# A change to a kernel

A Trainium2 kernel in Tile for eight cores. Each change is traced through the code before it is run; then its result is given, and at the end why.

## The inputs

From the reference program:

~~~python
kernel_name = 'mk_early_fusion_d1_tok_img768_r4_f5ef48'
~~~

The reference program's inputs, by name, type and shape, before any split over the cores:

~~~text
x: bfloat16 [16, 3, 224, 224]
txt: bfloat16 [16, 128, 192]
L0_tok_W: bfloat16 [192, 768]
L0_tok_b: bfloat16 [192]
L0_tok_class_token: bfloat16 [1, 192]
L0_tok_pos_embed: bfloat16 [197, 192]
L0_attn_W_qkv: bfloat16 [192, 576]
L0_attn_b_qkv: bfloat16 [576]
L0_ffn_Wg: bfloat16 [128, 192]
L0_ffn_e_bias: bfloat16 [128]
L0_ffn_W_gate_up: bfloat16 [128, 192, 928]
L0_ffn_W_down: bfloat16 [128, 464, 192]
L0_ffn_Wsg: bfloat16 [192, 928]
L0_ffn_Wsu: bfloat16 [192, 928]
L0_ffn_Wsd: bfloat16 [928, 192]
~~~

## The kernel

This version passes the check below. Parts that the changes do not touch are left out, as marked.

~~~python
import numpy as np
import ml_dtypes
# ... lines 3 to 8 stand in the diff
I32 = mybir.dt.int32
U32 = mybir.dt.uint32
ALU = mybir.AluOpType
AF = mybir.ActivationFunctionType
ALL8 = ("core_a", "core_b", "hbm")
GROUPS = [list(range(8))]
D = 192
S1 = 325
# ... lines 17 to 23 stand in the diff
PER = 16
NS = FAST * CAP
NTL = NS // 128
HS = 96
I = 464
IC = 116
FQ = NT * D // 128
HQ = FQ // 2 + 1
# ... lines 32 to 36 left out
def _pack(c, dt):
    off, o = {}, 0
    for k, v in c.items():
        off[k] = (o, v.shape[1])
        o += v.shape[1]
    return np.ascontiguousarray(np.concatenate(list(c.values()), axis=1).astype(dt)), off
def _consts():
    p = np.arange(128)
    r = np.arange(128)
    e16 = {}
    e16["id"] = np.eye(128)
    e16["ones"] = np.ones((128, 128))
    e16["rho"] = np.tile(((r % PER) * 8 + r // PER)[None, :], (128, 1))
    e16["lt"] = (r[None, :] < p[:, None]) * 1.0
    e16["ecol"] = p[:, None] * 1.0
    rows = np.zeros((128, 3, P))
    for tt in range(3):
        tok = 3 * np.arange(P) + tt
        rows[0, tt] = (tok >= 1) & (tok < 197)
        rows[1, tt] = tok == 0
    e16["brow"] = rows.reshape(128, -1)
    f16 = {}
    f16["id"] = np.eye(128)
    t = np.arange(384)[:, None]
    s = np.arange(T)[None, :]
    d = s - t
    m = np.where((d >= 0) & (t < S1) & (s < S1), 0.99 ** np.clip(d, 0, None), 0.0) / np.sqrt(192.0)
    f16["mask"] = np.concatenate([m[0:128], m[128:256, 128:], m[256:384, 256:]], axis=1)
    l16 = {}
    tri = np.zeros((128, 3, S1))
    for tt in range(3):
        tok = 3 * p[:P] + tt
        tri[:P, tt] = (tok[:, None] <= np.arange(S1)[None, :]) & (tok[:, None] < S1)
    l16["tri"] = tri.reshape(128, -1)
# ... lines 71 to 78 stand in the diff
    l32["jrow"] = np.tile(np.arange(CAP)[None, :], (128, 1))
# ... lines 80 to 93 stand in the diff
    with ExitStack() as es:
        cst = es.enter_context(tc.sbuf_pool(name="cst", bufs=1))
        wk = es.enter_context(tc.sbuf_pool(name="wk", bufs=2))
# ... lines 97 to 118 stand in the diff
        for i, dt in enumerate((BF16, F16, BF16, F32)):
            ct.append(cst.tile([128, packs[i][1]], dt, name=f"ct{i}"))
        def load_const(eng, i):
            eng.dma_start(out=ct[i][:], in_=packs[i][0][:, :])
        def const(i):
            def get(n, rows=128):
                o, w = packs[i][2][n]
                return ct[i][0:rows, o:o + w]
            return get
        CB, CH, CL, CF = (const(i) for i in range(4))
# ... lines 129 to 136 stand in the diff
        ebrow = cst.tile([128, 128], BF16, name="ebrow")
        nc.scalar.dma_start(out=ebrow[:], in_=ins["L0_ffn_e_bias"][:].unsqueeze(0).to_broadcast((128, 128)))
        bc = cst.tile([2, D], BF16, name="bc")
        nc.scalar.dma_start(out=bc[0:1], in_=ins["L0_tok_b"][:].unsqueeze(0))
        nc.scalar.dma_start(out=bc[1:2], in_=ins["L0_tok_class_token"][:, :])
        addt = []
        def load_addt(s, eng):
            a = addt[s]
            pos, txt = ins["L0_tok_pos_embed"], ins["txt"][s]
            eng.dma_start(out=a[0:65], in_=pos[0:195].rearrange("(p t) d -> p t d", t=3))
            eng.dma_start(out=a[65:66, 0:2], in_=pos[195:197].unsqueeze(0))
            eng.dma_start(out=a[65:66, 2:3], in_=txt[0:1].unsqueeze(0))
            eng.dma_start(out=a[66:108], in_=txt[1:127].rearrange("(p t) d -> p t d", t=3))
            eng.dma_start(out=a[108:109, 0:1], in_=txt[127:128].unsqueeze(0))
        for s in range(2):
            a = cst.tile([P, 3, D], BF16, name=f"addt{s}")
            addt.append(a)
            nc.vector.memset(a[96:P], 0.0)
# ... lines 155 to 168 stand in the diff
        nc.sync.dma_start(out=wg[:], in_=ins["L0_ffn_Wg"][:, :])
        load_const(nc.sync, 2)
        wsg = cst.tile([96, 2, 928], BF16, name="wsg")
        nc.sync.dma_start(out=wsg[:], in_=ins["L0_ffn_Wsg"][:, :].rearrange("(a p) d -> p a d", p=96))
        wsu = cst.tile([96, 2, 928], BF16, name="wsu")
# ... lines 174 to 181 stand in the diff
            sT.append(st)
            nc.gpsimd.memset(st[:, 1, 0:128], 0.0)
            nc.gpsimd.memset(st[:, 2, 0:256], 0.0)
        wT = cst.tile([112, 8, D], BF16, name="wT")
        nc.gpsimd.memset(wT[32:64], 0.0)
        for z in range(2):
            for half in range(2):
                pt = tr([48, 4, D], BF16)
                for ii in range(4):
                    i = half * 4 + ii + 8 * z
                    for a in range(2):
                        nc.tensor.transpose(pt[:, ii, 96 * a:96 * a + 96], wtok[:, a, i:768:16], CB("id", 96)[:, 0:96])
                dst = wT[64 * z:64 * z + 48, half * 4:half * 4 + 4, :]
                if half:
# ... lines 196 to 201 stand in the diff
        junk = cst.tile([128, 128], F32, name="junk")
        ebf = cst.tile([128, 1], F32, name="ebf")
        rho = cst.tile([128, 1], F32, name="rho")
        perm = cst.tile([128, 128], BF16, name="perm")
        eids = cst.tile([1, 128], I32, name="eids")
# ... lines 207 to 209 left out
        wgm = cst.tile([96, 2, PER], BF16, name="wgm")
        def order_experts():
            nc.vector.tensor_copy(out=ebf[:], in_=ebias[:])
            nc.vector.tensor_scalar(out=junk[:], in0=ebrow[:], scalar1=ebf[:], scalar2=None, op0=ALU.is_gt,
                                    op1=ALU.add, accum_out=gtc[:, 0:1])
            nc.vector.scalar_tensor_tensor(out=junk[:], in0=ebrow[:], scalar=ebf[:], in1=CB("lt"),
                                           op0=ALU.is_equal, op1=ALU.mult, accum_out=gtc[:, 1:2])
            nc.vector.tensor_tensor(out=rho[:], in0=gtc[:, 0:1], in1=gtc[:, 1:2], op=ALU.add)
            nc.vector.tensor_scalar(out=perm[:], in0=CB("rho"), scalar1=rho[:], scalar2=None, op0=ALU.is_equal)
            pe_ = mm([1, 128])
            nc.tensor.matmul(pe_[:], lhsT=CB("ecol"), rhs=perm[:], start=True, stop=True)
            nc.vector.tensor_copy(out=eids[:], in_=pe_[:])
            nc.vector.tensor_scalar(out=ebb[:], in0=CB("ones"), scalar1=ebf[:], scalar2=None, op0=ALU.mult)
            pb = mm([128, 128])
            nc.tensor.matmul(pb[:], lhsT=ebb[:], rhs=perm[:], start=True, stop=True)
            nc.scalar.activation(out=bias2[:], in_=pb[:], func=AF.Copy, scale=2.0)
        def order_router():
            pw = mm([96, 2, 128])
            for a in range(2):
                nc.tensor.matmul(pw[:, a, :], lhsT=wg[:, 96 * a:96 * a + 96], rhs=perm[:], start=True, stop=True)
            nc.vector.tensor_copy(out=wgT[:], in_=pw[:])
            nc.vector.tensor_copy(out=wgm[:], in_=wgT[:, :, bass.ds(pid * PER, PER)])
        def load_expert(k, gu, dn):
            e = nc.sync.value_load(eids[0:1, bass.ds(pid * PER + k, 1)], min_val=0, max_val=127)
            nc.sync.dma_start(out=gu[:], in_=ins["L0_ffn_W_gate_up"][bass.ds(e, 1)].rearrange(
                "o (a p) f -> p (o a) f", p=96))
            nc.sync.dma_start(out=dn[:], in_=ins["L0_ffn_W_down"][bass.ds(e, 1)].rearrange(
                "o (a p) f -> p (o a) f", p=IC))
        order_experts()
        hs = [cst.tile([P, 3, D], F32, name=f"h{s}") for s in range(2)]
        h2 = [cst.tile([P, 3, D], F32, name=f"h2{s}") for s in range(2)]
        rowi = [cst.tile([P, 3, ROW // 2], I32, name=f"rowt{s}") for s in range(2)]
        rowt = [r[:].bitcast(F16) for r in rowi]
        n2T = [cst.tile([96, 2, T], F16, name=f"n2T{s}") for s in range(2)]
# ... lines 244 to 249 stand in the diff
            nc.vector.tensor_scalar(out=ve[:], in0=mv[:, :, 1], scalar1=1e-5, scalar2=None, op0=ALU.add)
            rs = wk.tile([P, 3], F32, name="rs")
            nc.gpsimd.tensor_tensor(out=rs[:], in0=ve[:], in1=CF("mhalf", P), op=ALU.pow)
            return rs
        def ln_apply(src, dst, mv, rs):
            nm = wk.tile([P, 1], F32, name="nm")
            nc.vector.scalar_tensor_tensor(out=nm[:], in0=mv[:, 2, 0:1], scalar=-1.0, in1=rs[:, 2:3],
                                           op0=ALU.mult, op1=ALU.mult)
            nc.scalar.activation(out=dst[:, 2, 0:D], in_=src[:, 2, :], func=AF.Identity, scale=rs[:, 2:3], bias=nm[:])
            for t in range(2):
                nc.vector.tensor_scalar(out=dst[:, t, 0:D], in0=src[:, t, :], scalar1=mv[:, t, 0:1],
                                        scalar2=rs[:, t:t + 1], op0=ALU.subtract, op1=ALU.mult)
        def transpose_tokens(src, dst):
            for a in range(2):
# ... lines 264 to 272 stand in the diff
                pt = mm([P, D])
# ... lines 274 to 280 stand in the diff
                nc.vector.bn_stats(out=sts[:, t, :], in_=pt[:])
                nc.vector.bn_aggr(out=mv[:, t, :], in_=sts[:, t, :])
            st[s]["mv"], st[s]["rs"] = mv, ln_rsqrt(s, mv)
        def norm1(s):
            n = wk.tile([P, 3, D], F16, name="n")
# ... lines 286 to 311 stand in the diff
            qk, moff = st[s]["qk"], 0
            for tt in range(3):
                m = min(128, T - 128 * tt)
                w = T - 128 * tt
                pscore = mm([128, w])
                for a in range(2):
                    nc.tensor.matmul(pscore[0:m], lhsT=qk[:, 2 + a, 128 * tt:128 * tt + m],
                                     rhs=qk[:, a, 128 * tt:T], start=a == 0, stop=a == 1)
                nc.vector.tensor_tensor(out=sT[s][0:m, tt, 128 * tt:T], in0=pscore[0:m],
                                        in1=CH("mask", m)[:, moff:moff + w], op=ALU.mult)
                moff += w
        def mix(s):
            v = st[s]["v"]
            sts = wk.tile([P, 3, 6], F32, name="bnst")
            mv = wk.tile([P, 3, 2], F32, name="bnmv")
            for t in range(3):
                po = mm([P, D])
                for tt in range(3):
                    m = min(128, T - 128 * tt)
                    nc.tensor.matmul(po[:], lhsT=sT[s][0:m, tt, t:T:3], rhs=v[0:m, tt, :],
                                     start=tt == 0, stop=tt == 2)
                nc.vector.tensor_tensor(out=h2[s][:, t, :], in0=po[:], in1=hs[s][:, t, :], op=ALU.add)
                nc.vector.bn_stats(out=sts[:, t, :], in_=h2[s][:, t, :])
                nc.vector.bn_aggr(out=mv[:, t, :], in_=sts[:, t, :])
            st[s]["mv"], st[s]["rs"] = mv, ln_rsqrt(s, mv)
        def norm2(s):
            ln_apply(h2[s], rowt[s], st[s]["mv"], st[s]["rs"])
        def trans2(s):
            transpose_tokens(rowt[s], n2T[s])
        def logits(s):
            pl = mm([128, 3, 128])
            for t in range(3):
                for a in range(2):
                    nc.tensor.matmul(pl[0:P, t, :], lhsT=n2T[s][:, a, t:T:3], rhs=wgT[:, a, :],
                                     start=a == 0, stop=a == 1)
            th = wk.tile([P, 3, 128], F32, name="th")
            nc.scalar.activation(out=th[:], in_=pl[0:P], func=AF.Tanh, scale=0.5)
            st[s]["th"] = th
        def choose(s):
            th = st[s]["th"]
            ch = wk.tile([P, 3, 128], F32, name="ch")
            nc.vector.tensor_tensor(out=ch[:], in0=th[:], in1=bias2[0:P].unsqueeze(1).to_broadcast((P, 3, 128)),
                                    op=ALU.add)
            v8 = wk.tile([P, 3, 8], F32, name="v8")
            sel = wk.tile([P, 3, 128], BF16, name="sel")
# ... lines 357 to 360 left out
            pp = mm([128, S1])
            for t in range(3):
                nc.tensor.matmul(pp[:], lhsT=sel[:, t, :], rhs=CL("tri", P)[:, t * S1:t * S1 + S1],
                                 start=t == 0, stop=t == 2)
            if s == 0:
                nc.scalar.copy(out=Pl[:, 0:S1], in_=pp[:])
            else:
                nc.scalar.activation(out=Pl[:, S1:NT], in_=pp[:], func=AF.Identity, bias=Pl[:, S1 - 1:S1])
            sw = wk.tile([P, 3, 128], F32, name="sw")
            sm = wk.tile([P, 3], F32, name="sm")
            for t in range(3):
                nc.vector.scalar_tensor_tensor(out=sw[:, t, :], in0=th[:, t, :], scalar=1.0, in1=sel[:, t, :],
                                               op0=ALU.add, op1=ALU.mult, accum_out=sm[:, t:t + 1])
            nc.vector.tensor_scalar(out=sm[:], in0=sm[:], scalar1=2e-20, scalar2=0.4, op0=ALU.add, op1=ALU.mult)
            nc.vector.reciprocal(out=rowi[s][:, :, D // 2:D // 2 + 1].bitcast(F32), in_=sm[:].unsqueeze(2))
            nc.sync.dma_start(out=rows_my[s][0:324].rearrange("(p t) f -> p t f", t=3), in_=rowi[s][0:108])
            nc.sync.dma_start(out=rows_my[s][324:325].unsqueeze(0), in_=rowi[s][108:109, 0:1])
        wgu = [cst.tile([96, 2, 928], BF16, name=f"gu{k}") for k in range(FAST)]
# ... lines 379 to 399 stand in the diff
                                                  rearrange="R (S k) f -> S (R k) f")
            inc2 = cc.remote_dma_broadcast_einops(rview[1], rows_my[1][:].flatten(), remote_sem=cc.sems[2],
                                                  repeat="R c -> S R c")
            cc.wait_inc(cc.sems[1], inc1, acquire=[Pr[:]])
            cc.wait_inc(cc.sems[0], inc0, acquire=[rview[0]])
            cc.wait_inc(cc.sems[2], inc2, acquire=[rview[1]])
# ... lines 406 to 413 stand in the diff
                for a in range(2):
                    nc.tensor.matmul(pu[:], lhsT=wsu[:, a, IC * f:IC * f + IC], rhs=n2T[s][:, a, :],
                                     start=a == 0, stop=a == 1)
                sg = wk.tile([IC, T], BF16, name="sg")
                nc.scalar.activation(out=sg[:], in_=pg[:], func=AF.Silu)
                nc.vector.tensor_tensor(out=sint[s][:, f, :], in0=pu[:], in1=sg[:], op=ALU.mult)
# ... lines 420 to 426 stand in the diff
                nc.vector.tensor_tensor(out=base[:, t, :], in0=po[:], in1=h2[s][:, t, :], op=ALU.add)
            b = base_d[s * S1:s * S1 + S1]
            nc.sync.dma_start(out=b[0:324].rearrange("(p t) d -> p t d", t=3), in_=base[0:108])
            nc.sync.dma_start(out=b[324:325].unsqueeze(0), in_=base[108:109, 0:1])
        shared_up(0, range(0, 4))
        cnt = cst.tile([128, 1], F32, name="cnt")
        nc.vector.tensor_copy(out=cnt[:], in_=Pr[:, NT - 1:NT])
        pbase = mm([128, 1])
        nc.tensor.matmul(pbase[:], lhsT=CL("ctri"), rhs=Pr[:, NT - 1:NT], start=True, stop=True)
        lohi = cst.tile([128, 2], F32, name="lohi")
        nc.vector.tensor_copy(out=lohi[:, 0:1], in_=pbase[:])
        nc.vector.tensor_tensor(out=lohi[:, 1:2], in0=lohi[:, 0:1], in1=cnt[:], op=ALU.add)
        nc.vector.tensor_copy(out=Pg[:, NT:NT + 1], in_=CF("cval"))
        nc.vector.tensor_scalar(out=Pg[:, 0:NT], in0=Pr[:], scalar1=lohi[:, 0:1], scalar2=255.0,
# ... lines 441 to 453 stand in the diff
            for b in range(2):
                w = S1 + b
                pb = mm([nrow, w])
                nc.tensor.matmul(pb[:], lhsT=lh, rhs=Pg[:, S1 * b:S1 * b + w], start=True, stop=True)
                if on_act:
                    nc.scalar.activation(out=jk[0:nrow, b, :], in_=pb[:, 0:S1], func=AF.Sign, bias=jneg,
                                         accum_out=pidx[0:nrow, b:b + 1])
                else:
# ... lines 462 to 483 stand in the diff
        kuse = cst.tile([128, 1], F32, name="kuse")
        nc.vector.tensor_scalar(out=kuse[:], in0=cnt[:], scalar1=0.5, scalar2=None, op0=ALU.is_ge)
        kall = cst.tile([128, PER], BF16, name="kall")
        nc.vector.tensor_scalar(out=kall[:], in0=CF("kmask"), scalar1=0.5, scalar2=kuse[:], op0=ALU.is_lt,
                                op1=ALU.mult)
        pk = mm([1, PER])
        nc.tensor.matmul(pk[:], lhsT=CB("ones")[:, 0:1], rhs=kall[:], start=True, stop=True)
        krow = cst.tile([1, PER], F32, name="krow")
        nc.vector.tensor_scalar(out=krow[:], in0=pk[:], scalar1=0.5, scalar2=None, op0=ALU.is_ge)
        kmul = cst.tile([1, PER], F32, name="kmul")
        kmax = cst.tile([1, 8], F32, name="kmax")
        kone = cst.tile([1, PER], F32, name="kone")
        nc.vector.tensor_scalar(out=kone[:], in0=CF("jrow", 1)[:, 0:PER], scalar1=1.0, scalar2=None, op0=ALU.add)
        nc.vector.tensor_tensor(out=kmul[:], in0=krow[:], in1=kone[:], op=ALU.mult)
        nc.vector.max(out=kmax[:], in_=kmul[:])
# ... lines 499 to 505 stand in the diff
        ww = cst.tile([128, NTL], F32, name="ww")
        yt = cst.tile([128, NTL, D], BF16, name="yt")
        def pieces(k):
            lo, hi = k * CAP, (k + 1) * CAP
            res = []
            while lo < hi:
                m = lo // 128
                e = min(hi, (m + 1) * 128)
                res.append((m, lo - 128 * m, e - 128 * m))
                lo = e
            return res
        def gathered(m):
            xg = xi[:, m, :].bitcast(F16)
            pt = tr([96, 2, 128], F16)
            for a in range(2):
                nc.tensor.transpose(pt[:, a, :], xg[:, 96 * a:96 * a + 96], CH("id"))
            nc.vector.tensor_copy(out=xT[:, :, 128 * m:128 * m + 128], in_=pt[:])
            plg = mm([128, FAST])
# ... lines 524 to 527 left out
        def swiglu(gu, x, inter):
            for q in range(2):
                pg = mm([IC, 2, CAP])
                pu = mm([IC, 2, CAP])
                for pq, off in ((pg, 0), (pu, I)):
                    for cc_ in range(2):
                        f = off + IC * (2 * q + cc_)
                        for a in range(2):
                            nc.tensor.matmul(pq[:, cc_, :], lhsT=gu[:, a, f:f + IC], rhs=x[:, a, :],
                                             start=a == 0, stop=a == 1)
                sg = wk.tile([IC, 2, CAP], BF16, name="esg")
                nc.scalar.activation(out=sg[:], in_=pg[:], func=AF.Silu)
                nc.vector.tensor_tensor(out=inter[:, 2 * q:2 * q + 2, :], in0=pu[:], in1=sg[:], op=ALU.mult)
        def expert(k):
            inter = wk.tile([IC, 4, CAP], BF16, name="eint")
            swiglu(wgu[k], xT[:, :, k * CAP:(k + 1) * CAP], inter)
            prev = []
            o = 0
            for m, lo, hi in pieces(k):
                nc.vector.scalar_tensor_tensor(out=ww[lo:hi, m:m + 1], in0=tw[lo:hi, m, k:k + 1], scalar=1.0,
                                               in1=xi[lo:hi, m, D // 2:D // 2 + 1].bitcast(F32),
                                               op0=ALU.add, op1=ALU.mult)
                py = mm([128, D])
# ... lines 551 to 554 left out
                nc.vector.tensor_scalar(out=yt[lo:hi, m, :], in0=py[lo:hi], scalar1=ww[lo:hi, m:m + 1], scalar2=None,
                                        op0=ALU.mult)
                tk = toks[0:hi, m:m + 1] if lo == 0 else tokh[0:hi - lo, m:m + 1]
                d = nc.gpsimd.indirect_dma_start(
                    out=G[:, :], out_offset=bass.IndirectOffsetOnAxis(ap=tk, axis=0),
                    in_=yt[lo:hi, m, :], in_offset=None, compute_op=ALU.add)
# ... lines 561 to 575 stand in the diff
            dn = wk.tile([IC, 4, D], BF16, name="ldn", bufs=1)
            load_expert(k, gu, dn)
            km = wk.tile([128, 2], F32, name="km")
            nc.vector.tensor_copy(out=km[:, 0:1], in_=CF("kmask")[:, bass.ds(k, 1)])
            lh = wk.tile([128, 2], F32, name="lh")
            nc.vector.tensor_tensor(out=lh[:, 0:1], in0=lohi[:, 0:1], in1=km[:, 0:1], op=ALU.add)
            nc.vector.tensor_tensor(out=lh[:, 1:2], in0=lohi[:, 1:2], in1=km[:, 0:1], op=ALU.subtract)
            wgl = wk.tile([96, 2, 1], BF16, name="wgl")
            nc.vector.tensor_copy(out=wgl[:], in_=wgm[:, :, bass.ds(k, 1)])
            a1 = wk.tile([128, CAP], F32, name="a1")
            L = wk.tile([128, CAP], BF16, name="L")
# ... lines 587 to 603 stand in the diff
                for a in range(2):
                    nc.tensor.transpose(pt[:, a, HS * hf:HS * hf + HS],
                                        xl[:, hf, :].bitcast(F16)[:, 96 * a:96 * a + 96], CH("id", HS)[:, 0:HS])
            nc.vector.tensor_copy(out=x[:], in_=pt[:])
            inter = wk.tile([IC, 4, CAP], BF16, name="eint")
            swiglu(gu, x, inter)
            for hf in range(2):
                plg = mm([HS, 1])
                for a in range(2):
                    nc.tensor.matmul(plg[:], lhsT=x[:, a, HS * hf:HS * hf + HS], rhs=wgl[:, a, :],
                                     start=a == 0, stop=a == 1)
                t1 = wk.tile([HS, 1], F32, name="t1")
                nc.scalar.activation(out=t1[:], in_=plg[:], func=AF.Tanh, scale=0.5)
                w1 = wk.tile([HS, 1], F32, name="w1")
                nc.vector.scalar_tensor_tensor(out=w1[:], in0=t1[:], scalar=1.0,
                                               in1=xl[:, hf, D // 2:D // 2 + 1].bitcast(F32),
                                               op0=ALU.add, op1=ALU.mult)
                py = mm([HS, D])
                for f in range(4):
                    nc.tensor.matmul(py[:], lhsT=inter[:, f, HS * hf:HS * hf + HS], rhs=dn[:, f, :],
                                     start=f == 0, stop=f == 3)
                y = wk.tile([HS, D], BF16, name="y")
                nc.vector.tensor_scalar(out=y[:], in0=py[:], scalar1=w1[:], scalar2=None, op0=ALU.mult)
# ... lines 627 to 655 stand in the diff
~~~

## The check

Each version is built for the chip and then run in the instruction-level simulator with its race detector on. The run must end, and the outputs must be finite and agree with the reference within bounds. A version can fail by a data race, a semaphore race, a deadlock, NaN or inf, wrong values, a read of memory that it has not written, or a refusal by the build. The simulator fills memory that was never written with NaN and refuses most reads of bytes that still belong to an earlier tile. Tile gives a tile its slot at its first write; tiles of one tag take their slots in the order in which the code first writes them, while other ready work may be reordered; a deadlock over slots is found when the kernel is built.

## Change 1, to the kernel above

~~~diff
--- before.py
+++ after.py
@@ -3,6 +3,7 @@
 import concourse.bass as bass
 import concourse.tile as tile
 from concourse import mybir
+from concourse.replica_groups import get_cc_xor_peer_info
 F32 = mybir.dt.float32
 F16 = mybir.dt.float16
 BF16 = mybir.dt.bfloat16
@@ -17,7 +18,8 @@
 T = 327
 P = 109
 NT = 650
-NALL = 8 * NT
+OFF = 2 * NT
+NTOT = OFF + 8 * NT
 CAP = 192
 ROW = 200
 FAST = 4
@@ -71,8 +73,8 @@
     l16["ctri"] = ((p[:, None] % PER == p[None, :] % PER) & (p[:, None] // PER < p[None, :] // PER)) * 1.0
     k = np.arange(NS) // CAP
     l16["jj"] = np.where(k[None, :] == (p % PER)[:, None], np.arange(NS)[None, :] % CAP, -1.0)
-    c = np.arange(135)
-    l16["fold"] = (c[None, :] == 8 * (p % 16)[:, None] + 7) * 1.0
+    c = np.arange(67)
+    l16["fold"] = (c[None, :] == 4 * (p % 16)[:, None] + 3) * 1.0
     l32 = {}
     l32["mhalf"] = np.full((128, 3), -0.5)
     l32["kmask"] = np.where(np.arange(PER)[None, :] == (p % PER)[:, None], 0.0, 1000.0)
@@ -80,14 +82,15 @@
     slot = np.arange(NTL)[None, :] * 128 + p[:, None]
     l32["jt"] = (slot % CAP) * 1.0
     l32["jtn"] = -(slot % CAP) - 0.5
-    l32["dumpt"] = slot % CAP + float(NALL)
+    l32["dumpt"] = slot % CAP + NT + 50.0
     l32["jcol"] = np.stack([p, p + HS], axis=1) * 1.0
-    l32["dump"] = np.stack([p, p + HS], axis=1) + float(NALL)
-    l32["cval"] = (p // PER)[:, None] - 16.0
+    l32["dump"] = np.stack([p, p + HS], axis=1) + NT + 50.0
+    l32["cval"] = (p // PER)[:, None] + 2.0
     return _pack(e16, ml_dtypes.bfloat16), _pack(f16, np.float16), _pack(l16, ml_dtypes.bfloat16), _pack(l32, np.float32)
 def kernel(tc, ins, outs):
     nc = tc.nc
     out = outs[0]
+    zgap = nc.inline_tensor(np.zeros((16, 196 * 16), ml_dtypes.bfloat16), "zgap")
     packs = [(nc.inline_tensor(a, f"const{i}"), a.shape[1], o) for i, (a, o) in enumerate(_consts())]
     pid = nc.partition_id()
     from contextlib import ExitStack
@@ -97,22 +100,29 @@
         ps = es.enter_context(tc.psum_pool(name="ps", bufs=1))
         dr = es.enter_context(tc.tile_pool(name="dr", bufs=1, space=bass.MemoryType.DRAM))
         def mm(shape, dt=F32):
-            return ps.tile(shape, dt, name="mm", tag="mm", bufs=6)
+            return ps.tile(shape, dt, name="mm", tag="mm", bufs=4)
         def tr(shape, dt):
             return ps.tile(shape, dt, name="tr", tag="tr", bufs=2)
-        rows_all = dr.tile([NALL + 256, ROW // 2], I32, name="rows_all")
+        def sh(shape, dt=F32):
+            return ps.tile(shape, dt, name="sh", tag="sh", bufs=2)
+        rows_all = dr.tile([NTOT, ROW // 2], I32, name="rows_all")
         rows_my = [dr.tile([S1, ROW // 2], I32, name=f"rows_my{s}") for s in range(2)]
-        G = dr.tile([NALL + 256, D], BF16, name="G")
+        G = dr.tile([NTOT, D], BF16, name="G")
         base_d = dr.tile([NT, D], BF16, name="base_d")
         warm = cst.tile([1, 2], F32, name="warm")
         nc.vector.memset(warm[:], 0.0)
         nc.scalar.activation(out=warm[:, 1:2], in_=warm[:, 0:1], func=AF.Silu)
+        zt = cst.tile([128, 1104], BF16, name="zt")
+        nc.vector.memset(zt[:], 0.0)
         X = []
         for s in range(2):
-            xt = cst.tile([112, 16 + 196 * 16], BF16, name=f"X{s}")
+            xt = cst.tile([128, 4 * FQ], BF16, name=f"X{s}", tag=f"big{s}")
             X.append(xt)
             nc.vector.memset(xt[0:64, 0:16], 0.0)
-            nc.vector.memset(xt[32:64, 16:], 0.0)
+        def spin(n, w=512):
+            for _ in range(n):
+                pd = sh([128, w])
+                nc.tensor.matmul(pd[:], lhsT=zt[:, 0:128], rhs=zt[:, 0:w], start=True, stop=True)
         wtok = cst.tile([96, 2, 768], BF16, name="wtok")
         nc.scalar.dma_start(out=wtok[:], in_=ins["L0_tok_W"][:, :].rearrange("(a p) d -> p a d", p=96))
         ct = []
@@ -129,8 +139,9 @@
         load_const(nc.scalar, 0)
         def load_x(s):
             for c in range(3):
-                v = X[s][16 * c:16 * c + 16, 16:].rearrange("p (iy w) -> p iy w", iy=14)
+                v = X[s][16 * c:16 * c + 16, 16:3152].rearrange("p (iy w) -> p iy w", iy=14)
                 nc.sync.dma_start(out=v, in_=ins["x"][s, c].rearrange("(iy py) w -> py iy w", py=16))
+            nc.sync.dma_start(out=X[s][48:64, 16:3152], in_=zgap[:, :])
         load_x(0)
         ebias = cst.tile([128, 1], BF16, name="ebias")
         nc.scalar.dma_start(out=ebias[:], in_=ins["L0_ffn_e_bias"][:].rearrange("(p o) -> p o", o=1))
@@ -155,14 +166,9 @@
         load_addt(0, nc.scalar)
         load_x(1)
         load_addt(1, nc.sync)
-        wqkv = cst.tile([96, 2, 3 * D], BF16, name="wqkv")
-        nc.scalar.dma_start(out=wqkv[:], in_=ins["L0_attn_W_qkv"][:, :].rearrange("(a p) d -> p a d", p=96))
-        bqk = cst.tile([96, 4], BF16, name="bqk")
-        with nc.allow_non_contiguous_dma("bias columns"):
-            nc.sync.dma_start(out=bqk[:], in_=ins["L0_attn_b_qkv"][0:384].rearrange("(a p) -> p a", p=96),
-                              allow_slow_non_contiguous=True)
-        bv = cst.tile([1, D], BF16, name="bv")
-        nc.sync.dma_start(out=bv[:], in_=ins["L0_attn_b_qkv"][384:576].unsqueeze(0))
+        wqkv = cst.tile([97, 2, 3 * D], BF16, name="wqkv")
+        nc.scalar.dma_start(out=wqkv[96:97, 0], in_=ins["L0_attn_b_qkv"][:].unsqueeze(0))
+        nc.scalar.dma_start(out=wqkv[0:96], in_=ins["L0_attn_W_qkv"][:, :].rearrange("(a p) d -> p a d", p=96))
         load_const(nc.scalar, 3)
         load_const(nc.scalar, 1)
         wg = cst.tile([128, D], BF16, name="wg")
@@ -174,8 +180,11 @@
         nc.sync.dma_start(out=wsu[:], in_=ins["L0_ffn_Wsu"][:, :].rearrange("(a p) d -> p a d", p=96))
         wsd = cst.tile([IC, 8, D], BF16, name="wsd")
         nc.sync.dma_start(out=wsd[:], in_=ins["L0_ffn_Wsd"][:, :].rearrange("(a p) d -> p a d", p=IC))
-        zt = cst.tile([128, 1024], BF16, name="zt")
-        nc.gpsimd.memset(zt[:], 0.0)
+        spin(7)
+        every = [cst.tile([64, 8, FQ], BF16, name=f"every{h}") for h in range(2)]
+        nTs = [cst.tile([97, 2, T], F16, name=f"nT{s}") for s in range(2)]
+        for s in range(2):
+            nc.gpsimd.memset(nTs[s][96:97, 0], 1.0)
         sT = []
         for s in range(2):
             st = cst.tile([128, 3, T], F16, name=f"sT{s}")
@@ -196,6 +205,7 @@
                     nc.scalar.copy(out=dst, in_=pt[:])
                 else:
                     nc.vector.tensor_copy(out=dst, in_=pt[:])
+        spin(4)
         def shift(s):
             nc.vector.tensor_copy(out=X[s][64:112, 0:3144], in_=X[s][0:48, 8:3152])
         gtc = cst.tile([128, 2], F32, name="gtc")
@@ -244,6 +254,9 @@
         Pl = cst.tile([128, NT], BF16, name="Pl")
         for s in range(2):
             nc.gpsimd.memset(rowt[s][:, :, D:ROW], 0.0)
+        nc.vector.memset(every[0][:], 0.0)
+        for r in range(8):
+            nc.gpsimd.memset(every[1][:, r], 0.0)
         st = [dict() for _ in range(2)]
         def ln_rsqrt(s, mv):
             ve = wk.tile([P, 3], F32, name="ve")
@@ -264,9 +277,8 @@
                 pt = tr([96, 3, 128], F16)
                 for t in range(3):
                     nc.tensor.transpose(pt[:, t, 0:P], src[:, t, 96 * a:96 * a + 96], CH("id", P)[:, 0:P])
-                nc.scalar.copy(out=dst[:, a, :].rearrange("d (p t) -> d t p", t=3), in_=pt[:, :, 0:P])
+                nc.scalar.copy(out=dst[0:96, a, :].rearrange("d (p t) -> d t p", t=3), in_=pt[:, :, 0:P])
         def embed(s):
-            shift(s)
             sts = wk.tile([P, 3, 6], F32, name="bnst")
             mv = wk.tile([P, 3, 2], F32, name="bnmv")
             for t in range(3):
@@ -274,7 +286,7 @@
                 nc.tensor.matmul(pt[:], lhsT=CB("brow", 2)[:, t * P:t * P + P], rhs=bc[:], start=True, stop=False)
                 m = 66 if t < 2 else 65
                 for i in range(8):
-                    v = X[s][:].rearrange("q (j i) -> q j i", i=16)[:, t:t + 3 * m - 2:3, i]
+                    v = X[s][0:112, 0:3152].rearrange("q (j i) -> q j i", i=16)[:, t:t + 3 * m - 2:3, i]
                     nc.tensor.matmul(pt[0:m], lhsT=v, rhs=wT[:, i, :], start=False, stop=False)
                 nc.tensor.matmul(pt[:], lhsT=CB("id", P)[:, 0:P], rhs=addt[s][:, t, :], start=False, stop=True)
                 nc.scalar.copy(out=hs[s][:, t, :], in_=pt[:])
@@ -286,26 +298,28 @@
             ln_apply(hs[s], n, st[s]["mv"], st[s]["rs"])
             st[s]["n"] = n
         def trans1(s):
-            nT = wk.tile([96, 2, T], F16, name="nT")
-            transpose_tokens(st[s]["n"], nT)
-            st[s]["nT"] = nT
+            transpose_tokens(st[s]["n"], nTs[s])
         def qkv(s):
-            nT = st[s]["nT"]
+            nT = nTs[s]
             qk = wk.tile([96, 4, T], F16, name="qk")
-            for g in (0, 2, 1, 3):
+            for n, g in enumerate((0, 2, 1, 3)):
                 pq = mm([96, T])
                 for a in range(2):
-                    nc.tensor.matmul(pq[:], lhsT=wqkv[:, a, 96 * g:96 * g + 96], rhs=nT[:, a, :],
+                    kk = 97 - a
+                    nc.tensor.matmul(pq[:], lhsT=wqkv[0:kk, a, 96 * g:96 * g + 96], rhs=nT[0:kk, a, :],
                                      start=a == 0, stop=a == 1)
-                nc.scalar.activation(out=qk[:, g, :], in_=pq[:], func=AF.Identity, bias=bqk[:, g:g + 1])
+                if n % 2 == 1:
+                    nc.vector.tensor_copy(out=qk[:, g, :], in_=pq[:])
+                else:
+                    nc.scalar.copy(out=qk[:, g, :], in_=pq[:])
             v = wk.tile([128, 3, D], F16, name="v")
             for tt in range(3):
                 m = min(128, T - 128 * tt)
                 pv = mm([128, D])
-                nc.tensor.matmul(pv[0:m], lhsT=CB("ones", 1)[:, 0:m], rhs=bv[:], start=True, stop=False)
-                for a in range(2):
-                    nc.tensor.matmul(pv[0:m], lhsT=nT[:, a, 128 * tt:128 * tt + m], rhs=wqkv[:, a, 384:576],
-                                     start=False, stop=a == 1)
+                for a in range(2):
+                    kk = 97 - a
+                    nc.tensor.matmul(pv[0:m], lhsT=nT[0:kk, a, 128 * tt:128 * tt + m], rhs=wqkv[0:kk, a, 384:576],
+                                     start=a == 0, stop=a == 1)
                 nc.scalar.copy(out=v[0:m, tt, :], in_=pv[0:m])
             st[s]["qk"], st[s]["v"] = qk, v
         def scores(s):
@@ -379,21 +393,24 @@
         wdn = [cst.tile([IC, 4, D], BF16, name=f"dn{k}") for k in range(FAST)]
         for k in range(FAST):
             load_expert(k, wgu[k], wdn[k])
-        gz = G[0:5376].rearrange("(p a) d -> p (a d)", p=128)
+        nc.sync.dma_start(out=rows_all[NT:NT + 256].rearrange("(p a) d -> p (a d)", p=128),
+                          in_=zt[:, 0:2 * ROW].bitcast(I32))
+        gz = G[NTOT - 128 * 46:NTOT].rearrange("(p a) d -> p (a d)", p=128)
         for i in range(8):
-            nc.sync.dma_start(out=gz[:, 1008 * i:1008 * i + 1008], in_=zt[:, 0:1008])
-        nc.sync.dma_start(out=G[5376:NALL + 256].rearrange("(p a) d -> p (a d)", p=80), in_=zt[0:80, 0:D])
-        nc.sync.dma_start(out=rows_all[NALL:NALL + 256].rearrange("(p a) d -> p (a d)", p=128),
-                          in_=zt[:, 0:2 * ROW].bitcast(I32))
-        for stage in (embed, norm1, trans1, qkv, scores, mix, norm2, trans2, logits, choose):
-            if stage is logits:
-                order_router()
-            for s in range(2):
-                stage(s)
-        rview = rows_all[0:NALL].rearrange("(r s t) f -> s r (t f)", r=8, s=2)
+            nc.sync.dma_start(out=gz[:, 1104 * i:1104 * i + 1104], in_=zt[:])
+        with tc.high_priority():
+            shift(0)
+            shift(1)
+        for stage, s in ((embed, 0), (embed, 1), (norm1, 0), (trans1, 0), (qkv, 0), (norm1, 1), (trans1, 1),
+                         (scores, 0), (qkv, 1), (mix, 0), (norm2, 0), (scores, 1), (trans2, 0), (mix, 1)):
+            stage(s)
+        order_router()
+        for stage, s in ((logits, 0), (norm2, 1), (trans2, 1), (choose, 0), (logits, 1), (choose, 1)):
+            stage(s)
+        rview = rows_all[OFF:NTOT].rearrange("(r s t) f -> s r (t f)", r=8, s=2)
         Pg = cst.tile([128, NT + 1], BF16, name="Pg")
         Pr = cst.tile([128, NT], BF16, name="Pr")
-        with tc.collective(replica_groups=GROUPS, shared_outs=[rows_all[0:NALL], Pr[:]], sems=3) as cc:
+        with tc.collective(replica_groups=GROUPS, shared_outs=[rows_all[OFF:NTOT], Pr[:]], sems=3) as cc:
             inc0 = cc.remote_dma_broadcast_einops(rview[0], rows_my[0][:].flatten(), remote_sem=cc.sems[0],
                                                   repeat="R c -> S R c")
             inc1 = cc.remote_dma_broadcast_einops(Pr[:], Pl[:], remote_sem=cc.sems[1],
@@ -406,8 +423,8 @@
         sint = [cst.tile([IC, 8, T], BF16, name=f"sint{s}") for s in range(2)]
         def shared_up(s, fs):
             for f in fs:
-                pg = mm([IC, T])
-                pu = mm([IC, T])
+                pg = sh([IC, T])
+                pu = sh([IC, T])
                 for a in range(2):
                     nc.tensor.matmul(pg[:], lhsT=wsg[:, a, IC * f:IC * f + IC], rhs=n2T[s][:, a, :],
                                      start=a == 0, stop=a == 1)
@@ -420,7 +437,7 @@
         def shared_down(s):
             base = wk.tile([P, 3, D], BF16, name="base")
             for t in range(3):
-                po = mm([P, D])
+                po = sh([P, D])
                 for f in range(8):
                     nc.tensor.matmul(po[:], lhsT=sint[s][:, f, t:T:3], rhs=wsd[:, f, :],
                                      start=f == 0, stop=f == 7)
@@ -441,13 +458,13 @@
                                 op0=ALU.add, op1=ALU.min)
         La = cst.tile([128, NS], BF16, name="La")
         Lb = cst.tile([128, NS], BF16, name="Lb")
-        for hf in range(2):
-            sl = slice(hf * NS // 2, (hf + 1) * NS // 2)
+        for hf in range(3):
+            sl = slice(hf * NS // 3, (hf + 1) * NS // 3)
             nc.vector.tensor_scalar(out=La[:, sl], in0=CL("jj")[:, sl], scalar1=lohi[:, 1:2], scalar2=None,
                                     op0=ALU.is_lt)
             nc.vector.scalar_tensor_tensor(out=Lb[:, sl], in0=CL("jj")[:, sl], scalar=lohi[:, 0:1], in1=La[:, sl],
                                            op0=ALU.is_ge, op1=ALU.mult)
-        def find(nrow, lh, jcol, jneg, idx, cv, on_act):
+        def find(nrow, lh, jcol, jneg, dump, tok, on_act):
             pf = []
             jk = wk.tile([128, 2, S1], BF16, name="jk", bufs=4)
             pidx = wk.tile([128, 2], F32, name="pidx", bufs=4)
@@ -462,22 +479,24 @@
                     nc.vector.tensor_scalar(out=jk[0:nrow, b, :], in0=pb[:, 0:S1], scalar1=jcol, scalar2=None,
                                             op0=ALU.is_le, op1=ALU.add, accum_out=pidx[0:nrow, b:b + 1])
                 pf.append(pb)
-            nc.vector.tensor_scalar(out=cv, in0=pf[1][:, S1:S1 + 1], scalar1=float(NT), scalar2=16.0 * NT,
-                                    op0=ALU.mult, op1=ALU.add)
-            nc.vector.tensor_tensor(out=idx, in0=pidx[0:nrow, 0:1], in1=pidx[0:nrow, 1:2], op=ALU.add)
+            cidx = wk.tile([128, 1], F32, name="cidx", bufs=4)
+            nc.vector.scalar_tensor_tensor(out=cidx[0:nrow], in0=pf[1][:, S1:S1 + 1],
+                                           scalar=-2.0 * NT if on_act else float(NT), in1=pidx[0:nrow, 0:1],
+                                           op0=ALU.mult, op1=ALU.add)
             if on_act:
-                nc.vector.tensor_scalar(out=idx, in0=idx, scalar1=-0.5, scalar2=float(S1), op0=ALU.mult, op1=ALU.add)
-            nc.vector.tensor_tensor(out=idx, in0=idx, in1=cv, op=ALU.add)
-        idxs = cst.tile([128, NTL], F32, name="idxs")
-        cvs = cst.tile([128, NTL], F32, name="cvs")
+                nc.vector.tensor_scalar(out=cidx[0:nrow], in0=cidx[0:nrow], scalar1=pidx[0:nrow, 1:2], scalar2=-0.5,
+                                        op0=ALU.add, op1=ALU.mult)
+                nc.vector.tensor_scalar(out=tok, in0=cidx[0:nrow], scalar1=float(S1), scalar2=dump,
+                                        op0=ALU.add, op1=ALU.max)
+            else:
+                nc.vector.tensor_scalar(out=tok, in0=cidx[0:nrow], scalar1=pidx[0:nrow, 1:2], scalar2=dump,
+                                        op0=ALU.add, op1=ALU.max)
         toks = cst.tile([128, NTL], U32, name="toks")
         tokh = cst.tile([64, NTL], U32, name="tokh")
         xi = cst.tile([128, NTL, ROW // 2], I32, name="xi")
         for m in range(NTL):
             find(128, Lb[:, 128 * m:128 * m + 128], CF("jt")[:, m:m + 1], CF("jtn")[:, m:m + 1],
-                 idxs[:, m:m + 1], cvs[:, m:m + 1], m % 2 == 1)
-            nc.vector.tensor_tensor(out=toks[:, m:m + 1], in0=idxs[:, m:m + 1], in1=CF("dumpt")[:, m:m + 1],
-                                    op=ALU.min)
+                 CF("dumpt")[:, m:m + 1], toks[:, m:m + 1], m % 2 == 1)
             nc.gpsimd.indirect_dma_start(
                 out=xi[:, m, :], out_offset=None, in_=rows_all[:, :],
                 in_offset=bass.IndirectOffsetOnAxis(ap=toks[:, m:m + 1], axis=0))
@@ -499,7 +518,6 @@
         kint = cst.tile([1, 1], I32, name="kint")
         nc.vector.tensor_copy(out=kint[:], in_=kmax[:, 0:1])
         shared_up(0, range(4, 8))
-        shared_down(0)
         nc.vector.tensor_copy(out=tokh[:], in_=toks[64:128, :])
         xT = cst.tile([96, 2, NS], F16, name="xT")
         tw = cst.tile([128, NTL, FAST], F32, name="tw")
@@ -561,15 +579,17 @@
                 for q in prev:
                     tc.declare_no_dep(d.ins, q.ins, reason="tokens of one expert are distinct")
                 prev.append(d)
-        fill = [lambda: shared_up(1, range(0, 3)), lambda: shared_up(1, range(3, 6)),
-                lambda: shared_up(1, range(6, 8)), lambda: shared_down(1)]
+        fill = [lambda: (shared_down(0), shared_up(1, range(0, 3))), lambda: shared_up(1, range(3, 8)),
+                lambda: shared_down(1), lambda: None]
         for k in range(FAST):
             for m in ((0, 1), (2,), (3, 4), (5,))[k]:
                 gathered(m)
             expert(k)
             fill[k]()
-        bsum = cst.tile([128, FQ], BF16, name="bsum")
-        nc.sync.dma_start(out=bsum[:], in_=base_d[:, :].flatten().rearrange("(q x) -> q x", q=128))
+        bsum = [cst.tile([64, FQ], BF16, name=f"bsum{h}") for h in range(2)]
+        for h in range(2):
+            nc.sync.dma_start(out=bsum[h][:],
+                              in_=base_d[h * S1:h * S1 + S1].rearrange("t d -> (t d)").rearrange("(q x) -> q x", q=64))
         kend = nc.values_load(kint[0:1, 0:1], min_val=0, max_val=PER)
         with tc.For_i(FAST, kend, 1) as k:
             gu = wk.tile([96, 2, 928], BF16, name="lgu", bufs=1)
@@ -587,17 +607,13 @@
             nc.vector.tensor_scalar(out=a1[:], in0=CF("jrow"), scalar1=lh[:, 1:2], scalar2=None, op0=ALU.is_lt)
             nc.vector.scalar_tensor_tensor(out=L[:], in0=CF("jrow"), scalar=lh[:, 0:1], in1=a1[:], op0=ALU.is_ge,
                                            op1=ALU.mult)
-            idx = wk.tile([HS, 2], F32, name="idx")
-            cv = wk.tile([HS, 2], F32, name="cv")
             xl = wk.tile([HS, 2, ROW // 2], I32, name="xl")
             tok = wk.tile([HS, 2], U32, name="tok")
             x = wk.tile([96, 2, CAP], F16, name="xTl")
             pt = tr([96, 2, CAP], F16)
             for hf in range(2):
-                find(HS, L[:, HS * hf:HS * hf + HS], CF("jcol", HS)[:, hf:hf + 1], None, idx[:, hf:hf + 1],
-                     cv[:, hf:hf + 1], False)
-                nc.vector.tensor_tensor(out=tok[:, hf:hf + 1], in0=idx[:, hf:hf + 1],
-                                        in1=CF("dump", HS)[:, hf:hf + 1], op=ALU.min)
+                find(HS, L[:, HS * hf:HS * hf + HS], CF("jcol", HS)[:, hf:hf + 1], None,
+                     CF("dump", HS)[:, hf:hf + 1], tok[:, hf:hf + 1], False)
                 nc.gpsimd.indirect_dma_start(
                     out=xl[:, hf, :], out_offset=None, in_=rows_all[:, :],
                     in_offset=bass.IndirectOffsetOnAxis(ap=tok[:, hf:hf + 1], axis=0))
@@ -627,29 +643,47 @@
                 nc.gpsimd.indirect_dma_start(
                     out=G[:, :], out_offset=bass.IndirectOffsetOnAxis(ap=tok[:, hf:hf + 1], axis=0),
                     in_=y[:], in_offset=None, compute_op=ALU.add)
-        Gr = [cst.tile([128, 4 * FQ], BF16, name=f"Gr{h}") for h in range(2)]
-        fin = cst.tile([128, FQ], BF16, name="fin")
-        gview = G[0:NALL].flatten().rearrange("(s p e) -> s p e", s=8, p=16)
+        Gr = [cst.tile([128, 4 * FQ], BF16, name=f"Gr{h}", tag=f"big{h}") for h in range(2)]
+        fin = [cst.tile([64, FQ], BF16, name=f"fin{h}") for h in range(2)]
+        gview = G[OFF:NTOT].rearrange("t d -> (t d)").rearrange("(s h p e) -> h s p e", s=8, h=2, p=16)
         with tc.collective(replica_groups=GROUPS, shared_outs=[Gr[0][:], Gr[1][:]], sems=2) as cc:
-            incs = [cc.remote_dma_broadcast_einops(Gr[h][:], gview[:, :, h * 4 * FQ:(h + 1) * 4 * FQ],
-                                                   remote_sem=cc.sems[h], rearrange="R S p f -> S (R p) f")
+            incs = [cc.remote_dma_broadcast_einops(Gr[h][:], gview[h], remote_sem=cc.sems[h],
+                                                   rearrange="R S p f -> S (R p) f")
                     for h in range(2)]
             for h in range(2):
                 cc.wait_inc(cc.sems[h], incs[h], acquire=[Gr[h][:]])
         cut = (0, HQ, FQ)
-        pf = [mm([128, cut[b + 1] - cut[b]]) for b in range(2)]
-        for b in range(2):
-            nc.tensor.matmul(pf[b][:], lhsT=CB("id"), rhs=bsum[:, cut[b]:cut[b + 1]], start=True, stop=False)
-        for j in range(8):
+        for h in range(2):
+            pf = [mm([64, cut[b + 1] - cut[b]]) for b in range(2)]
             for b in range(2):
-                o = (j % 4) * FQ
-                nc.tensor.matmul(pf[b][:], lhsT=CL("fold")[:, 7 - j:135 - j],
-                                 rhs=Gr[j // 4][:, o + cut[b]:o + cut[b + 1]], start=False, stop=j == 7)
-        nc.scalar.copy(out=fin[:, 0:HQ], in_=pf[0][:])
-        nc.vector.tensor_copy(out=fin[:, HQ:FQ], in_=pf[1][:])
-        every = cst.tile([128, 8, FQ], BF16, name="every")
-        with tc.collective(replica_groups=GROUPS, shared_outs=[every[:]], sems=1) as cc:
-            inc = cc.remote_dma_broadcast_einops(every[:], fin[:], remote_sem=cc.sems[0], repeat="R p f -> S p R f")
-            cc.wait_inc(cc.sems[0], inc, acquire=[every[:]])
-        nc.sync.dma_start(out=out[:, :, :].rearrange("b t d -> (b t d)").rearrange("(r q x) -> q r x", r=8, q=128),
-                          in_=every[:])
+                nc.tensor.matmul(pf[b][:], lhsT=CB("id", 64)[:, 0:64], rhs=bsum[h][:, cut[b]:cut[b + 1]],
+                                 start=True, stop=False)
+            if h == 0:
+                spin(16)
+            for j in range(4):
+                for b in range(2):
+                    nc.tensor.matmul(pf[b][:], lhsT=CL("fold")[:, 3 - j:67 - j],
+                                     rhs=Gr[h][:, j * FQ + cut[b]:j * FQ + cut[b + 1]], start=False, stop=j == 3)
+            nc.scalar.copy(out=fin[h][:, 0:HQ], in_=pf[0][:])
+            nc.vector.tensor_copy(out=fin[h][:, HQ:FQ], in_=pf[1][:])
+        with tc.collective(replica_groups=GROUPS, shared_outs=[every[0][:], every[1][:]], sems=2) as cc:
+            for arm in tc.SwitchCoreId([mybir.EngineType.Pool]):
+                rank = arm.logical % 8
+                if rank:
+                    to = get_cc_xor_peer_info(arm.logical, rank, node_id_4=arm.node_id_4)
+                    for h in range(2):
+                        cc.remote_dma(every[h][:, rank], fin[h][:], remote_sem=cc.sems[h], pid=to.peer_pid,
+                                      routing_id=to.peer_routing_id, dma_engine_mask=to.peer_dma_mask)
+                else:
+                    cc.wait_entry_barrier(synchronizes=[])
+                    for h in range(2):
+                        inc = 0
+                        for r in range(1, 8):
+                            back = get_cc_xor_peer_info(arm.logical, r, node_id_4=arm.node_id_4)
+                            inc += bin(back.peer_dma_mask).count("1")
+                        cc.wait_inc(cc.sems[h], inc, acquire=[every[h][:]])
+        oview = out[:, :, :].rearrange("(r h) t d -> h r (t d)", h=2)
+        for h in range(2):
+            o = oview[h].rearrange("r (q x) -> q r x", q=64)
+            nc.scalar.dma_start(out=o[:, 0], in_=fin[h][:])
+            nc.sync.dma_start(out=o[:, 1:8], in_=every[h][:, 1:8])
~~~

### Trace

1. Hunks in order, without judgement.
 - Import of `get_cc_xor_peer_info`; `NALL` becomes `OFF = 1300` and `NTOT = 6500`; `fold` narrows to 67 columns; `dumpt`, `dump` and `cval` change.
 - `zgap` constant; `mm` 6 to 4 slots, new PSUM tag `sh` (2); `rows_all` and `G` get `NTOT` rows; `zt` [128,1104] moves up; `X` becomes [128,3900] under tag `big{s}`; `spin`.
 - `load_x` adds a zero DMA; `wqkv` gets a bias row 96; `every` and `nTs` are allocated early.
 - `shift` leaves `embed`; `qkv` folds the bias into K=97; stages are reordered.
 - Zeroing of `rows_all` and `G`; shared FFN moves to `sh`; `find` writes tokens itself; `shared_down(0)` moves.
 - `bsum`, `Gr`, `fin` and the fold split by sample; the last gather becomes sends to one core.

2. Token arithmetic. A found slot has one selected row p, so the last column of `pb` gives `p // 16 + 2`. On the Vector form, `cidx` = 650(c+2) + pidx0, then + pidx1: rank 0 starts at 1300 = `OFF`, rank 7 ends at 5850+649 = 6499, inside 6500 rows. On the Scalar form the two sums total 650 − 2·le. The code forms (−1300(c+2) + 650 − 2·le)·(−0.5) + 325 = 650(c+2) + le, the same value.

3. Does an empty slot land on initialised rows? All of `pb` is 0, so le = 650 and c contributes 0; the token is max(650, 700 + j) = 700..891. Found tokens are at least 1300, so max leaves them alone. `rows_all[NT:NT + 256]` is zeroed over 650..905: 256·100/128 = 200 words per partition against 400 bf16 of `zt` bitcast to 200. The loop uses only 96 rows of `dump`, also ending at 891. Rows 0..649 and 906..1299 stay unwritten, and no index reaches them.

4. `G`: 6500 − 5888 = 612, so zeroing covers 612..6499; each partition has 46·192 = 8832 elements, eight pieces of 1104. Both dump rows and data are covered before `compute_op=ALU.add`. Dump rows of one expert remain distinct, which `declare_no_dep` relies on.

5. `X`: can embed read unwritten bytes? Rows 0..47 are loaded at columns 16..3151, rows 48..63 by `zgap` (16×3136), and columns 0..15 of rows 0..63 by memset. `shift` fills rows 64..111, columns 0..3143. The largest read is j=196, i=7: column 3143. Rows 112..127 and columns past 3151 are never read as `X`. Both `shift` calls precede the embed calls in code, and high priority does not remove their dependencies on the loads.

6. Tag `big{h}`: `X{h}` and `Gr{h}` are both 7800 bytes per partition, one slot. `Gr` is first written by the collective that lists it in `shared_outs`. All readers of `X` are in `shift` and `embed`, long before; a release exists without any dependency on `Gr`, so no cycle. Could a remote core write early into another core's `X`? Each core's logits depend on its embeddings, the first collective depends on the chosen rows, and `G` depends on that collective's data from all eight cores; the second one cannot start while any core is still embedding.

7. `qkv`: for a=0 K=97 and for a=1 K=96. `wqkv[96:97, 0]` holds 576 biases, `nTs[s][96:97, 0]` holds 1.0; row 96 of a=1 is never read. `transpose_tokens` now writes `dst[0:96, a, :]`, which fits `n2T` as well. Columns 0..383 serve q and k, 384..575 v, matching the old split, and start/stop flags open and close each group once.

8. Stage order. `bnmv` has two slots: embed 0, embed 1, then mix 0 needs embed 0's slot, released by norm1(0) and `ln_rsqrt`, both earlier. mix 1 needs norm1(1), also earlier. Each `st[s]["mv"]` is read by `norm1` before `mix` replaces it. `Pl[:, S1 - 1:S1]` is written in choose(0) before choose(1). The wait chain is intact.

9. PSUM: 4 + 2 + 2 = 8 banks. Each `find` holds two `mm` tiles, swiglu two, and neither needs a third to release them. `shared_up` holds `pg` and `pu` in `sh`, freed by Silu and the multiply before the next f. At the end `pf` for h=0 holds two banks while `spin(16)` cycles in `sh`; h=1 takes the other two. Spin tiles have no reader, so each is released after its matmul. The Trainium skill says one start clears its whole bank in the written quadrants; separate tiles hold separate banks, so the open groups survive.

10. Fold. 325·192 = 62400 = 16·3900 = 64·975. With `fold[:, 3 - j:67 - j]`, output m matches when m = 4(p%16) + j, for j=0 columns 3..66 and j=3 columns 0..63. Source partition 16R+p is summed over R. `bsum[h]` has the same 64×975 split. Widths 488 and 487 fit one bank.

11. `shared_down(0)` now runs in `fill[0]`, `shared_down(1)` in `fill[2]`; both write `base_d` before `bsum` loads it in code. `sint` is complete for each: f 0..3 then 4..7 for sample 0, 0..2 and 3..7 for sample 1.

12. Space. `every` grows by 15600 bytes; sharing `X` with `Gr` saves 28208 − 15600 = 12608; split `bsum` and `fin` add 3900. Growth is near 7 KB. Visible tiles sum to roughly 200000 of about 212992 bytes, leaving some 10 KB.

13. Final exchange. Rank r sends `fin[h]` to the core with index XOR r, that is rank 0 of the group, into `every[h][:, rank]`. Slots 1..7 are distinct. Rank 0 waits per h on its own semaphore for the sum of seven masks' bit counts, and acquires `every[h]` before the output DMA. Slot 0 comes straight from `fin[h]`, and `(r h)` gives batch 2r+h, the old order.
 Does another rank read unwritten data? Both `every` tiles are fully memset, so its reads are finite zeros. Its output is incomplete, though; the printed check does not say which cores' outputs are compared. The zero fill shows that only rank 0 is meant to carry the result.
 Could the memset hit data arriving at rank 0? It precedes the collective listing both tiles in `shared_outs`.

14. Operands of `find`: one PSUM tensor input, SBUF pointer scalars of F32, U32 output in SBUF; all legal for VectorE.

15. Weighing: no certain fault follows. The riskiest access is the remote write of `every[h][:, rank]`, closed by `cc.wait_inc(cc.sems[h], inc, acquire=[every[h][:]])`. The residual doubts are outputs of other ranks and the mask count. The forecast is a pass.

Verdict before the run: it passes the check (chance of passing: 77 in 100).

### Result

The version failed with a data race.

~~~text
concourse.bass_interp.WorkerRaceCondition: Worker process crashed during simulation: 2 (exit code 1), 3 (exit code 1), 4 (exit code 1), 5 (exit code 1), 6 (exit code 1), 7 (exit code 1), 8 (exit code 1)
Worker 2 raised bass_rust.RaceCondition: Single-core race (core 1)
READ(G_115) without proper synchronization with prior op WRITE(G_115) that updates DMASW3_88 to 32, but this READ only waited on DMASW3_88 >= 16. Both are SDMA packets (numbered per (queue, engine) ring, over the whole run, in the order their producers registered them): prior is packet #11 on SWDGE queue 0 (qPoolDynamic) engine 3; current is packet #12 on SWDGE queue 0 (qPoolDynamic) engine 6: different SDMA engines of one queue, and nothing but a waited semaphore orders packets across engines. Remedy: wait the earlier DMA's semaphore before issuing the later one, or keep every packet of one d [cut]
Prior Instruction I-1212 :  PL DMACopy wait:S[DMASW1_88]>=32 out=[dt.bfloat16@G_115_set:[[192, 6500], [1, 192]]] in=[dt.bfloat16@yt_936_set+576:[[1152, 128], [1, 192]], dt.uint32@toks_790_set+3:[[6, 128], [1, 1]], R[Pool_last_index_1210]] queue=qPoolDynamic mode=Copy oob_is_err=True cce_op=AluOpType.add single_packet=False ant_dge_precooked=False  update:S[DMASW3_88]+=16 layer=timed_kernel
Current Instruction I-1300 :  PL DMACopy wait:S[DVE_88]>=191 out=[dt.bfloat16@G_115_set:[[192, 6500], [1, 192]]] in=[dt.bfloat16@yt_936_set+74496:[[1152, 64], [1, 192]], dt.uint32@tokh_791_set+4:[[6, 64], [1, 1]], R[Pool_last_index_1298]] queue=qPoolDynamic mode=Copy oob_is_err=True cce_op=AluOpType.add single_packet=False ant_dge_precooked=False  update:S[DMASW4_88]+=16 layer=timed_kernel
~~~

## Trying a fix

The prior scatter reads `yt` at +576 with `toks` +3: expert 2, m=3. The current one reads +74496 with `tokh` +4: expert 3, m=4, partitions 64..127. Both accumulate into `G`. Six gathers and four earlier scatters take packets 0..9, so expert 2's scatters are #10 and #11. Its m=3 scatter is #11, on `DMASW3_88`: its m=4 scatter was issued first, which `declare_no_dep` permits. Likely expert 3 depends on the code-later m=4 scatter alone, whose completion covers the other only when issued last. The changed `mm` slots or `fill` likely moved the schedule; the printed text cannot single one out. The remedy is cut. A repair must order both scatters of an expert before the next expert's, for example through a semaphore. Dropping the exemption does so for every expert; the loop's scatters have none.

~~~diff
--- before.py
+++ after.py
@@ -577,7 +577,4 @@
                     out=G[:, :], out_offset=bass.IndirectOffsetOnAxis(ap=tk, axis=0),
                     in_=yt[lo:hi, m, :], in_offset=None, compute_op=ALU.add)
-                for q in prev:
-                    tc.declare_no_dep(d.ins, q.ins, reason="tokens of one expert are distinct")
-                prev.append(d)
         fill = [lambda: (shared_down(0), shared_up(1, range(0, 3))), lambda: shared_up(1, range(3, 8)),
                 lambda: shared_down(1), lambda: None]
~~~

Every scatter into `G` now keeps its dependency on the preceding one, so a wait on the last write covers the whole chain and the two pieces of an expert cannot change places. No tile, slot or byte count changes. The extra waits add no cycle, since each piece's data depends on no later scatter. The main risk is a second fault, hidden so far, in the final collective with its Pool arms and remote sends. Chance of passing: 76 in 100.

The patched version passed the check.

The pass bears out that the exemption between an expert's two scatters let the next expert's scatter go unordered behind one of them. Which change line moved the schedule, and that m=4 "was issued first", an inference from packet and semaphore numbers, stay untested. The patched version was not run on a chip. It cures the fault but adds more order than needed: the two scatters of one expert write distinct rows and can no longer overlap. No other printed line holds such an exemption.

## Why change 1 failed

The rule: each accumulate into `G` must be ordered behind both pieces of the preceding expert, because one token can be chosen by both experts. The Trainium skill's DMA page says that an accumulate landing between another's read and write is lost, and that only completion semaphores order DMAs, so on a chip one expert's contribution to a token could be lost. The exemption also stands in the passing kernel. No printed line protects it there; likely its schedule and semaphore waits happened to cover the pair.

The trace in hindsight. Step 4 stopped short: "Dump rows of one expert remain distinct, which `declare_no_dep` relies on." That sentence is true, but it tests the exemption only within one expert and never asks whether the next expert is ordered behind both pieces. Step 15 inherited the gap: its "no certain fault follows" was wrong, and the fault lay in this core's own accumulates into `G`, not in the remote write of `every` that it called the riskiest access. Step 11 examined `fill` for `base_d` and `sint`, not for what separates the scatters of successive experts.

The printed code shows where to ask: `prev` is local to each call, two pieces write `G` without mutual order, and nothing names both for the next call. The change reorders `fill`, moves the shared matmuls to `sh` and rewrites `find`, so the schedule that spared the old version was not guaranteed. That the wait for both pieces is missing is shown by the message, not by a printed line; the patched version, in which the pieces are ordered, passed.

Step 12 shows no sum behind its "roughly 200000"; the items it lists do come to a net growth of 6892 bytes, though it leaves out small ones, such as 160 bytes more for `zt` and 384 fewer for the dropped `bv`.

To carry over. Where `declare_no_dep` frees several accumulating DMAs into one tensor from each other, check that the next accumulate, write or read that can touch the same rows is ordered behind each of them, and recheck it when a change moves the surrounding work.
